# Order of the three block-inverse matmul groups inside the tensor engine's two visits per turn, in the heads stage

A Trainium2 kernel in raw Bass, reviewed for correctness before it was run.

## The reference

~~~python
import numpy as np
import jax
import jax.numpy as jnp
def _softmax(x, axis=-1):
    return jax.nn.softmax(x, axis=axis)
def _gelu(x):
    return jax.nn.gelu(x, approximate=True)
def _silu(x):
    return jax.nn.silu(x)
def _sigmoid(x):
    return jax.nn.sigmoid(x)
def _layernorm(x, axis=-1, eps=1e-05):
    m = jnp.mean(x, axis=axis, keepdims=True)
    v = jnp.var(x, axis=axis, keepdims=True)
    return (x - m) / jnp.sqrt(v + eps)
def _scatter_add(tgt, idx, src, axis=0):
    return tgt.at[idx].add(src)
def _segment_sum(src, seg, n):
    return jax.ops.segment_sum(src, seg, n)
kernel_name = 'mk_prb_d1_jaxref_r4_efdf30'
def setup_inputs(seed: int=0):
    np.random.seed(seed)
    _w = jnp.asarray
    def _L0_attn_setup():
        import jax, jax.numpy as jnp
        import numpy as np
        H = 16
        DK = 128
        DV = 128
        HID = 512
        KS = 4
        def _causal_dwconv(x, w, b):
            xc = jnp.transpose(x, (0, 2, 1))
            out = jax.lax.conv_general_dilated(xc, w[:, None, :], window_strides=(1,), padding=[(KS - 1, 0)], feature_group_count=xc.shape[1], dimension_numbers=('NCH', 'OIH', 'NCH'))
            out = out + b[None, :, None]
            return jnp.transpose(out, (0, 2, 1))
        def _forward(x, Wq, Wk, Wv, Wa, ba, Wb, bb, Wg, Wo, qcw, qcb, kcw, kcb, vcw, vcb, ln_w, ln_b):
            B, T, _ = x.shape
            q = jax.nn.silu(_causal_dwconv(x @ Wq, qcw, qcb))
            k = jax.nn.silu(_causal_dwconv(x @ Wk, kcw, kcb))
            v = jax.nn.silu(_causal_dwconv(x @ Wv, vcw, vcb))
            q = q.reshape(B, T, H, DK)
            k = k.reshape(B, T, H, DK) * DK ** (-0.5)
            v = v.reshape(B, T, H, DV)
            alpha = jax.nn.sigmoid(x @ Wa + ba)
            beta = jax.nn.sigmoid(x @ Wb + bb)
            qT = jnp.transpose(q, (1, 0, 2, 3))
            kT = jnp.transpose(k, (1, 0, 2, 3))
            vT = jnp.transpose(v, (1, 0, 2, 3))
            aT = jnp.transpose(alpha, (1, 0, 2))
            bT = jnp.transpose(beta, (1, 0, 2))
            def step(S, inps):
                qt, kt, vt, at, bt = inps
                Sk = jnp.einsum('bhvk,bhk->bhv', S, kt)
                err = Sk - vt
                S = at[..., None, None] * S - bt[..., None, None] * (err[..., None] * kt[:, :, None, :])
                ot = jnp.einsum('bhvk,bhk->bhv', S, qt)
                return (S, ot)
            S0 = jnp.zeros((B, H, DV, DK), x.dtype)
            _, oT = jax.lax.scan(step, S0, (qT, kT, vT, aT, bT))
            o = jnp.transpose(oT, (1, 0, 2, 3))
            mu = jnp.mean(o, axis=-1, keepdims=True)
            var = jnp.mean(jnp.square(o - mu), axis=-1, keepdims=True)
            o = (o - mu) * jax.lax.rsqrt(var + 1e-05) * ln_w + ln_b
            g = jax.nn.sigmoid(x @ Wg).reshape(B, T, H, DV)
            o = (o * g).reshape(B, T, H * DV)
            return o @ Wo
        key = jax.random.key(seed)
        ks = jax.random.split(key, 16)
        s = 0.02
        inp = {'x': jax.random.normal(ks[0], (4, 512, HID), jnp.float32), 'Wq': jax.random.normal(ks[1], (HID, H * DK), jnp.float32) * s, 'Wk': jax.random.normal(ks[2], (HID, H * DK), jnp.float32) * s, 'Wv': jax.random.normal(ks[3], (HID, H * DV), jnp.float32) * s, 'Wa': jax.random.normal(ks[4], (HID, H), jnp.float32) * s, 'ba': jnp.zeros((H,), jnp.float32), 'Wb': jax.random.normal(ks[5], (HID, H), jnp.float32) * s, 'bb': jnp.zeros((H,), jnp.float32), 'Wg': jax.random.normal(ks[6], (HID, H * DV), jnp.float32) * s, 'Wo': jax.random.normal(ks[7], (H * DV, HID), jnp.float32) * s, 'qcw': jax.random.normal(ks[8], (H * DK, KS), jnp.float32) * 0.3, 'qcb': jnp.zeros((H * DK,), jnp.float32), 'kcw': jax.random.normal(ks[9], (H * DK, KS), jnp.float32) * 0.3, 'kcb': jnp.zeros((H * DK,), jnp.float32), 'vcw': jax.random.normal(ks[10], (H * DV, KS), jnp.float32) * 0.3, 'vcb': jnp.zeros((H * DV,), jnp.float32), 'ln_w': jnp.ones((DV,), jnp.float32), 'ln_b': jnp.zeros((DV,), jnp.float32)}
        return inp
    _L0_attn_in = _L0_attn_setup()
    def _L0_ffn_setup():
        import jax, jax.numpy as jnp
        import numpy as np
        E, H, I, TOPK = (16, 512, 352, 4)
        B, S = (2, 256)
        key = jax.random.key(seed)
        ks = jax.random.split(key, 6)
        hidden_states = jax.random.normal(ks[0], (B, S, H), dtype=jnp.float32)
        topk_idx = jax.random.randint(ks[1], (B, S, TOPK), 0, E)
        topk_weight = jax.random.uniform(ks[2], (B, S, TOPK), dtype=jnp.float32) / TOPK
        gate_weight = jax.random.normal(ks[3], (E, I, H), dtype=jnp.float32) * (1.0 / np.sqrt(H))
        up_weight = jax.random.normal(ks[4], (E, I, H), dtype=jnp.float32) * (1.0 / np.sqrt(H))
        down_weight = jax.random.normal(ks[5], (E, H, I), dtype=jnp.float32) * (1.0 / np.sqrt(I))
        return {'hidden_states': hidden_states, 'topk_idx': topk_idx, 'topk_weight': topk_weight, 'gate_weight': gate_weight, 'up_weight': up_weight, 'down_weight': down_weight}
    _L0_ffn_in = _L0_ffn_setup()
    _d = {'L0_attn_x': _L0_attn_in['x'], 'L0_attn_Wq': _L0_attn_in['Wq'], 'L0_attn_Wk': _L0_attn_in['Wk'], 'L0_attn_Wv': _L0_attn_in['Wv'], 'L0_attn_Wa': _L0_attn_in['Wa'], 'L0_attn_ba': _L0_attn_in['ba'], 'L0_attn_Wb': _L0_attn_in['Wb'], 'L0_attn_bb': _L0_attn_in['bb'], 'L0_attn_Wg': _L0_attn_in['Wg'], 'L0_attn_Wo': _L0_attn_in['Wo'], 'L0_attn_qcw': _L0_attn_in['qcw'], 'L0_attn_qcb': _L0_attn_in['qcb'], 'L0_attn_kcw': _L0_attn_in['kcw'], 'L0_attn_kcb': _L0_attn_in['kcb'], 'L0_attn_vcw': _L0_attn_in['vcw'], 'L0_attn_vcb': _L0_attn_in['vcb'], 'L0_attn_ln_w': _L0_attn_in['ln_w'], 'L0_attn_ln_b': _L0_attn_in['ln_b'], 'L0_ffn_topk_idx': _L0_ffn_in['topk_idx'], 'L0_ffn_topk_weight': _L0_ffn_in['topk_weight'], 'L0_ffn_gate_weight': _L0_ffn_in['gate_weight'], 'L0_ffn_up_weight': _L0_ffn_in['up_weight'], 'L0_ffn_down_weight': _L0_ffn_in['down_weight']}
    _x0 = _d['L0_attn_x']
    _d['L0_attn_x'] = jax.random.normal(jax.random.fold_in(jax.random.key(seed), 1), (2, 2048, 512), dtype=_x0.dtype)
    del _x0
    return _d
def reference(L0_attn_x, L0_attn_Wq, L0_attn_Wk, L0_attn_Wv, L0_attn_Wa, L0_attn_ba, L0_attn_Wb, L0_attn_bb, L0_attn_Wg, L0_attn_Wo, L0_attn_qcw, L0_attn_qcb, L0_attn_kcw, L0_attn_kcb, L0_attn_vcw, L0_attn_vcb, L0_attn_ln_w, L0_attn_ln_b, L0_ffn_topk_idx, L0_ffn_topk_weight, L0_ffn_gate_weight, L0_ffn_up_weight, L0_ffn_down_weight):
    def _L0_attn_ref(x, Wq, Wk, Wv, Wa, ba, Wb, bb, Wg, Wo, qcw, qcb, kcw, kcb, vcw, vcb, ln_w, ln_b):
        import jax, jax.numpy as jnp
        import numpy as np
        H = 16
        DK = 128
        DV = 128
        HID = 512
        KS = 4
        def _causal_dwconv(x, w, b):
            xc = jnp.transpose(x, (0, 2, 1))
            out = jax.lax.conv_general_dilated(xc, w[:, None, :], window_strides=(1,), padding=[(KS - 1, 0)], feature_group_count=xc.shape[1], dimension_numbers=('NCH', 'OIH', 'NCH'))
            out = out + b[None, :, None]
            return jnp.transpose(out, (0, 2, 1))
        def _forward(x, Wq, Wk, Wv, Wa, ba, Wb, bb, Wg, Wo, qcw, qcb, kcw, kcb, vcw, vcb, ln_w, ln_b):
            B, T, _ = x.shape
            q = jax.nn.silu(_causal_dwconv(x @ Wq, qcw, qcb))
            k = jax.nn.silu(_causal_dwconv(x @ Wk, kcw, kcb))
            v = jax.nn.silu(_causal_dwconv(x @ Wv, vcw, vcb))
            q = q.reshape(B, T, H, DK)
            k = k.reshape(B, T, H, DK) * DK ** (-0.5)
            v = v.reshape(B, T, H, DV)
            alpha = jax.nn.sigmoid(x @ Wa + ba)
            beta = jax.nn.sigmoid(x @ Wb + bb)
            qT = jnp.transpose(q, (1, 0, 2, 3))
            kT = jnp.transpose(k, (1, 0, 2, 3))
            vT = jnp.transpose(v, (1, 0, 2, 3))
            aT = jnp.transpose(alpha, (1, 0, 2))
            bT = jnp.transpose(beta, (1, 0, 2))
            def step(S, inps):
                qt, kt, vt, at, bt = inps
                Sk = jnp.einsum('bhvk,bhk->bhv', S, kt)
                err = Sk - vt
                S = at[..., None, None] * S - bt[..., None, None] * (err[..., None] * kt[:, :, None, :])
                ot = jnp.einsum('bhvk,bhk->bhv', S, qt)
                return (S, ot)
            S0 = jnp.zeros((B, H, DV, DK), x.dtype)
            _, oT = jax.lax.scan(step, S0, (qT, kT, vT, aT, bT))
            o = jnp.transpose(oT, (1, 0, 2, 3))
            mu = jnp.mean(o, axis=-1, keepdims=True)
            var = jnp.mean(jnp.square(o - mu), axis=-1, keepdims=True)
            o = (o - mu) * jax.lax.rsqrt(var + 1e-05) * ln_w + ln_b
            g = jax.nn.sigmoid(x @ Wg).reshape(B, T, H, DV)
            o = (o * g).reshape(B, T, H * DV)
            return o @ Wo
        return _forward(x, Wq, Wk, Wv, Wa, ba, Wb, bb, Wg, Wo, qcw, qcb, kcw, kcb, vcw, vcb, ln_w, ln_b)
    def _L0_ffn_ref(hidden_states, topk_idx, topk_weight, gate_weight, up_weight, down_weight):
        import jax, jax.numpy as jnp
        import numpy as np
        E, H, I, TOPK = (16, 512, 352, 4)
        B, S = (2, 256)
        b, s, h = hidden_states.shape
        n_tokens = b * s
        topk = topk_idx.shape[-1]
        x = hidden_states.reshape(n_tokens, h)
        flat_expert = topk_idx.reshape(-1)
        flat_weight = topk_weight.reshape(-1).astype(hidden_states.dtype)
        perm = jnp.argsort(flat_expert)
        tok = jnp.repeat(jnp.arange(n_tokens), topk)[perm]
        xs = x[tok]
        group_sizes = jnp.bincount(flat_expert, length=E).astype(jnp.int32)
        gate = jax.lax.ragged_dot(xs, jnp.swapaxes(gate_weight, 1, 2), group_sizes)
        up = jax.lax.ragged_dot(xs, jnp.swapaxes(up_weight, 1, 2), group_sizes)
        h_act = jax.nn.silu(gate) * up
        down = jax.lax.ragged_dot(h_act, jnp.swapaxes(down_weight, 1, 2), group_sizes)
        w_sorted = flat_weight[perm]
        out = jnp.zeros((n_tokens, h), hidden_states.dtype).at[tok].add(down * w_sorted[:, None])
        return out.reshape(b, s, h)
    x = L0_attn_x
    xn = _layernorm(x, axis=-1)
    x = x + _L0_attn_ref(xn, L0_attn_Wq, L0_attn_Wk, L0_attn_Wv, L0_attn_Wa, L0_attn_ba, L0_attn_Wb, L0_attn_bb, L0_attn_Wg, L0_attn_Wo, L0_attn_qcw, L0_attn_qcb, L0_attn_kcw, L0_attn_kcb, L0_attn_vcw, L0_attn_vcb, L0_attn_ln_w, L0_attn_ln_b) + _L0_ffn_ref(xn, L0_ffn_topk_idx, L0_ffn_topk_weight, L0_ffn_gate_weight, L0_ffn_up_weight, L0_ffn_down_weight)
    return x
_drawn_inputs = setup_inputs
def setup_inputs(seed=0):
    import zlib
    import numpy as np
    out = dict(_drawn_inputs(seed))
    spreads = {'L0_attn_ba': (0.0, 0.8),
     'L0_attn_bb': (0.0, 0.765),
     'L0_attn_qcb': (0.0, 0.1),
     'L0_attn_kcb': (0.0, 0.1),
     'L0_attn_vcb': (0.0, 0.1),
     'L0_attn_ln_w': (1.0, 0.2),
     'L0_attn_ln_b': (0.0, 0.1)}
    factors = {}
    for name, (base, spread) in spreads.items():
        noise = np.random.default_rng([zlib.crc32(name.encode()), seed]).standard_normal(out[name].shape)
        drawn = base * np.exp(spread * noise) if base else spread * noise
        out[name] = jnp.asarray(drawn.astype(out[name].dtype))
    for name, factor in factors.items():
        out[name] = (out[name] * factor).astype(out[name].dtype)
    return out
~~~

## The kernel before

This version passed the check below.

Parts that the change does not touch are left out, as marked.

~~~python
from contextlib import ExitStack
import concourse.bass as bass
import concourse.mybir as mybir
F32 = mybir.dt.float32
F32R = mybir.dt.float32r
I32 = mybir.dt.int32
ALU = mybir.AluOpType
ACT = mybir.ActivationFunctionType
P = 128
B, T, HID = 2, 2048, 512
H, D = 16, 128
KS = 4
NT = B * T
KC = HID // P
C = 128
G = 4
GT = G * C
GROUPS = T // GT
NG = NT // GT
NH = B * H
E, I, TOPK = 16, 352, 4
IC = [(0, 128), (128, 128), (256, 96)]
S_K = float(D) ** -0.5
EPS = 1e-5
SB = 16
TB = 32
NB = P // SB
STEPS = 38
UNROLL = 3
CHAIN = {0: 0, 7: 1, 8: 2, 11: 3, 15: 4, 18: 5, 19: 6, 22: 7, 23: 8, 26: 9, 28: 10, 36: 11}
PIECES = [len(range(-(-48 * i // STEPS), -(-48 * (i + 1) // STEPS))) for i in range(STEPS)]
PJ_OF = [[0, 1, 2, 0], [1, 2, 0, 1], [2, 0, 1, 2], [0, 1, 2, 1]]
PJ_FREED = [[(1, 0), (1, 3), (1, 2), (0, 0)], [(1, 1), (1, 2), (1, 3), (0, 0)],
            [(1, 1), (1, 2), (1, 3), (0, 0)], [(1, 1), (1, 2), (1, 3), (0, 1)]]
A_AT, KT_AT, VT_AT, ON_TURN_AT, L_AT = 4, 1, 9, 22, 18
VISIT_AT = {20: 0, 1: 1}
SOLVE_AT = {34: (0, 1), 0: (1, 4), 3: (4, 6), 4: (6, 9), 7: (9, 11), 10: (11, 14), 12: (14, 15)}
T16P_AT, POW_AT, QG_AT, OG_AT, DIAG_AT, LC_AT = 12, 13, 24, 25, 22, 18
AT_AT, K_AT, T16_AT, TN64_AT, DECAY_AT, LT_AT = 7, 4, 18, 17, 7, 18
BN_AT, AGGR_AT, ON_AT = 4, 6, 20
YB_AT, TT_AT = 31, 3
CONV_AT = {8: (0, 0), 10: (0, 1), 14: (0, 2), 21: (1, 0), 22: (1, 1), 25: (1, 2), 26: (2, 0), 33: (2, 1), 34: (2, 2)}
VSILU_AT, GATE_AT, DIAGB_AT, VROWS_AT, KSILU_AT, QSILU_AT, OT_AT = 1, 23, 3, 10, 15, 35, 24
PLACE_AT = {32: (0, 1), 6: (2, 3)}
TN_PLACE_AT = 4
MT32_AT, TT64_AT, MT64_AT, TT128_AT = 26, 12, 35, 4
O_AT = {13: 0, 17: 1, 25: 2, 1: 3}
TAP_AT = {7: 0, 17: 1, 26: 2}
TILES, TILE0 = 6, 4
TILE_CUT_AT = {20: (0, 1), 26: (1, 1), 33: (2, 1), 4: (3, 0)}
TILE_AT = 2
CUT_AT = {(3, 13): 0, (3, 21): 1, (3, 28): 2, (0, 19): 3}
ROUND_E, ROUND_T, RING = 4, 11, 3
EXPERT_AT = {0: 2, 3: 3, 6: 4, 8: 5}
WO_AT, W_AT = {1: 0, 3: 1, 5: 2, 7: 3}, 9
SOLVE_PER = 2 * (SB - 1)
BUILT = 12
# ... lines 58 to 67 left out
def program(nc, x, Wq, Wk, Wv, Wab, bab, Wg, Wo, taps, ln_w, ln_b, topk_idx, topk_weight, gate_up, down, out):
    with ExitStack() as ctx:
        def sb(name, shape, dt=F32):
            return ctx.enter_context(nc.sbuf_tensor(name, shape, dt))
        xT_hi_d = nc.dram_tensor("xT_hi_d", (NG + GROUPS, P, KC, GT), F32, kind="Internal").ap()
        xT_lo_d = nc.dram_tensor("xT_lo_d", (NG + GROUPS, P, KC, GT), F32, kind="Internal").ap()
        alpha_d = nc.dram_tensor("alpha_d", (NG, H, GT), F32, kind="Internal").ap()
        beta_d = nc.dram_tensor("beta_d", (NG, H, GT), F32, kind="Internal").ap()
        gamma_d = nc.dram_tensor("gamma_d", (NG, H, G * (1 + C)), F32, kind="Internal").ap()
        scale_d = nc.dram_tensor("scale_d", (NG, H, GT), F32, kind="Internal").ap()
        oT_d = nc.dram_tensor("oT_d", (NH, P, T), F32, kind="Internal").ap()
        base_d = nc.dram_tensor("base_d", (P // SB, 2, SB, G * SB), F32, kind="Internal").ap()
        route_d = nc.dram_tensor("route_d", (E, GT), F32, kind="Internal").ap()
# ... lines 81 to 85 left out
        bank = [ctx.enter_context(nc.psum_tensor(f"bank{i}", [P, 512], F32)) for i in range(8)]
# ... lines 87 to 98 left out
def prepare(nc, bank, ident, pow_half, moe, x0, w_raw, w_cut, weights, inputs, xT_d, gates_d, route_d):
    x_rows, wo_rows, Wab, bab, topk_idx, topk_weight, gate_up, down = inputs
    xT_hi_d, xT_lo_d = xT_d
    GATE, UP, DOWN, PREP = bank[0], bank[1], bank[2:6], bank[6:8]
    TT = GT // P
    with ExitStack() as ctx:
        def sb(name, shape, dt=F32):
            return ctx.enter_context(nc.sbuf_tensor(name, shape, dt))
        def sem(name):
            return ctx.enter_context(nc.semaphore(name))
# ... lines 109 to 192 left out
        FINAL = E // ROUND_E - 1
# ... lines 194 to 317 left out
        def _(pool):
# ... lines 319 to 324 left out
            pool.iota(number[:], pattern=[[1, E]], base=0, channel_multiplier=0,
                      allow_small_or_imprecise_dtypes=True).then_inc(number_built, 1)
            def down_low(r, u):
                wait(pool, dn_hi_done, r * ROUND_T + u + 1)
                pool.tensor_tensor(dn_lo[:, slot(u)], dn_raw[:, slot(u)], dn_hi[:, slot(u)].bitcast(F32), ALU.subtract)\
                    .then_inc(dn_lo_done, 1)
            def deviation(g):
                wait(pool, veps_done, 2 * g + 2)
                pool.tensor_tensor(rstd[:], veps[:], pow_half[:], ALU.pow).then_inc(rstd_done, 1)
            def low(g, tiles):
                for i in tiles:
                    cols = slice(i * P, (i + 1) * P)
# ... lines 337 to 459 left out
        def _(act):
# ... lines 461 to 470 left out
            def take(g, tiles):
                for i in tiles:
# ... lines 473 to 479 left out
                    act.activation(xT[:, :, cols], tile, ACT.Copy)
                    act.activation(parts(g)[0][:, :, cols], tile, ACT.Copy).then_inc(hi_done, 1)
            def gates(g):
                wait(act, z_done, g + 1)
# ... lines 484 to 595 left out
def heads(nc, bank, ident, pow_half, xT_hi_d, xT_lo_d, gates_d, base_d, oT_d, x_hi, x_lo, w_raw, w_cut, weights, taps, ln_w, ln_b,
          x_rows, out_rows):
    NPROJ = len(weights)
    alpha_d, beta_d, gamma_d, scale_d = gates_d
    with ExitStack() as ctx:
        def sb(name, shape, dt=F32):
            return ctx.enter_context(nc.sbuf_tensor(name, shape, dt))
        def sem(name):
            return ctx.enter_context(nc.semaphore(name))
# ... lines 605 to 626 left out
        LT = sb("LT", [P, GROUPS, G, C])
# ... lines 628 to 637 left out
        MT = sb("MT", [P, G, 2 * TB])
        TT = sb("TT", [P, 3, G, C])
        AT = sb("AT", [P, 2, G, C])
        k_rows = sb("k_rows", [P, 2, G, D])
        v_rows = sb("v_rows", [P, 2, G, D])
        S = sb("S", [P, D])
        R = sb("R", [P, D])
# ... lines 645 to 653 left out
        PJ, WL, WH, TR, CO, OB = bank[0:3], bank[3], bank[4], bank[5], bank[6], bank[7][:, 0:D]
# ... lines 655 to 745 left out
        def chunk(c):
            return slice(c * C, (c + 1) * C)
        def quad(q):
            return slice(q * TB, (q + 1) * TB)
        def half(c):
            return c // 2
        def cut_head(hh, g):
# ... lines 753 to 759 left out
        def _(sp):
# ... lines 761 to 777 left out
            def load_beta(hh, g):
                q = g % 2
                sp.dma_start(beta[:, q], gate_row(beta_d, hh, g).rearrange("o (c p) -> p (o c)", p=P),
                             allow_slow_non_contiguous=True).then_inc(beta_loaded[q], 16)
            def load_gamma(hh, g):
                q = g % 2
                sp.dma_start(gamma[:, q].rearrange("p c t -> p (c t)"),
                             gate_row(gamma_d, hh, g).to_broadcast([P, G * (1 + C)])).then_inc(gamma_loaded[q], 16)
            def load_scale(hh, g):
                q = g % 2
                sp.dma_start(scale[:, q], gate_row(scale_d, hh, g).rearrange("o (c p) -> p (o c)", p=P),
                             allow_slow_non_contiguous=True).then_inc(scale_loaded[q], 16)
            def spread(hh, g, d):
                at = counter(hh, g)
                for half in range(2):
                    if half == 0:
                        sp.wait_ge(lc_done, at(1, d + 1))
                    sp.dma_start(base_d[:, half], Lc[:].rearrange("p c t -> p (c t)")).then_inc(base_stored, 16)
                sp.wait_ge(base_stored, at(32, d + 1))
                row = SB * G * SB
# ... lines 798 to 800 left out
            def load_tile(j):
                cols = slice((TILE0 + j) * P, (TILE0 + j + 1) * P) if j < TILES else slice(0, P)
                for i in range(NPROJ):
                    sp.wait_ge(wlo_done, (NH + j - 2) * NPROJ + i + 1)
                    sp.dma_start(w_raw[:, i], oT[0, :, KC * i:KC * i + KC, cols]).then_inc(w_loaded[i], 16)
            def load_xt(j):
                sp.dma_start(conv[j % 3][:, 0:GT], x_rows[(TILE0 + j) * P:(TILE0 + j + 1) * P, :]).then_inc(xt_loaded[j % 3], 16)
# ... lines 808 to 810 left out
            def next_tiles(tile):
# ... lines 812 to 819 left out
                if 0 < tile < TILES - 2:
                    sp.wait_ge(y_stored[(tile - 1) % 3], 16 * ((tile - 1) // 3 + 1))
                    load_xt(tile + 2)
            def turn(hh, g, x_next=None, b_next=1, after_next=True, tile=None):
                at = counter(hh, g)
                after = (hh, g + 1) if g < 3 else (hh + 1, 0)
# ... lines 826 to 909 left out
        def _(pool):
# ... lines 911 to 928 left out
            for base, step, mult in ((-SB, -TB, 1), (TB - 1, TB, -1)):
                pool.affine_select(out=part, in_=part, compare_op=ALU.is_ge, fill=0.0, base=base,
                                   pattern=[[step, P // TB], [0, SB]], channel_multiplier=mult).then_inc(built, 1)
                n += 1
                pool.wait_ge(built, n)
# ... lines 934 to 940 left out
            pool.wait_ge(compact_built, 2)
            def turn(pool, hh, g, n, chain, late, mid, inv, proj, ln, tile=None):
                at = counter(hh, g)
                par, cur = (g + 1) % 2, g % 2
                for s in range(STEPS):
# ... lines 946 to 960 left out
                    if proj and s == LC_AT:
                        pool.wait_ge(diag_done, at(4, 5))
                        pool.tensor_tensor(diag, diag, same_c[:].rearrange("p (c t) -> p c t", c=1)
                                           .to_broadcast([P, G, TB]), ALU.mult).then_inc(masked, 1)
                        wait(pool, solve_done, at(SOLVE_PER, 4))
                        pool.wait_ge(masked, at(1, 5))
                        pool.tensor_tensor(Lc[:], diag[:, :, 0:SB], diag[:, :, SB:TB], ALU.add).then_inc(lc_done, 1)
                    if inv and s == T16P_AT:
                        pool.wait_ge(solve_done, at(SOLVE_PER, 4))
                        wait(pool, mid_done, at(2, 2))
                        wait(pool, placed, at(4, 2))
                        pool.tensor_tensor(TTb[:, par].rearrange("p c (q t) -> p c q t", t=SB),
                                           Tc[:].rearrange("p c (o t) -> p c o t", o=1).to_broadcast([P, G, TB // SB, SB]),
                                           same_c[:].rearrange("p (c q t) -> p c q t", c=1, t=SB)
                                           .to_broadcast([P, G, TB // SB, SB]), ALU.mult).then_inc(t16_done, 1)
                    if ln and s == POW_AT:
                        pool.wait_ge(veps_done, at(1, 0))
                        pool.tensor_tensor(rstd[:], veps[:], pow_half[:], ALU.pow).then_inc(rstd_done, 1)
                    if late and s == QG_AT:
                        pool.wait_ge(silu_done, at(3, 1, 2))
                        pool.wait_ge(gamma_loaded[par], row_loads(hh, g + 1))
                        wait(pool, chain_done, at(12, 0))
                        pool.tensor_tensor(q_gamma[:, par].rearrange("p (c t) -> p c t", c=G),
                                           qT[:, (n + 1) % 3].rearrange("p (c t) -> p c t", c=G),
                                           gamma[:, par, :, 1:1 + C], ALU.mult).then_inc(q_gamma_done, 1)
                    if ln and s == OG_AT:
                        pool.wait_ge(oT_done, at(1, 0))
# ... lines 988 to 999 left out
        def _(dve):
# ... lines 1001 to 1011 left out
            dve.wait_ge(compact_built, 2)
            def turn(dve, hh, g, n, chain, late, mid, inv, proj, ln, tile=None):
                at = counter(hh, g)
                par, cur = (g + 1) % 2, g % 2
                for s in range(STEPS):
# ... lines 1017 to 1036 left out
                    if ln and s == K_AT:
                        dve.wait_ge(stats_done, at(4, 0))
                    if late and s == K_AT:
                        dve.wait_ge(k_turned, at(1, 2))
                        m = G - 1 if g == 2 else G
                        dve.tensor_tensor(k_rows[:, par, 0:m], TR[:, 0:m * D].rearrange("p (c d) -> p c d", c=m),
                                          decay[:, (n + 1) % 3, 0:m, C:C + 1].to_broadcast([P, m, D]), ALU.mult).then_inc(k_done, 1)
                    if chain and s in CHAIN:
                        k = CHAIN[s]
                        c, r = k // 3, k % 3
                        if r == 0 and not (g == 0 and c == 0):
                            dve.wait_ge(chain_done, at(12, 0, k + 1))
                            if c == (1 if g == 0 else 0):
                                dve.wait_ge(v_done, at(1, 1))
                                dve.wait_ge(scale_loaded[cur], row_loads(hh, g))
                            dve.scalar_tensor_tensor(out=R[:], in0=CO[:, 0:D], scalar=scale[:, cur, c:c + 1],
                                                     in1=v_rows[:, cur, c], op0=ALU.mult, op1=ALU.add)\
                               .then_inc(r_done, 2 if g == 0 and c == 1 else 1)
                        if r == 2:
# ... lines 1056 to 1062 left out
                            else:
                                dve.scalar_tensor_tensor(out=S[:], in0=S[:], scalar=gamma[:, cur, c, C:C + 1],
                                                         in1=CO[:, 2 * D:3 * D], op0=ALU.mult, op1=ALU.add)\
                                   .then_inc(s_done, 1)
                    if inv and s == T16_AT:
                        dve.wait_ge(t16_done, at(1, 4))
                        wait(dve, mid_done, at(2, 1, 1))
                        wait(dve, tn_placed, at(2, 2))
                        dve.transpose(Tnb[:, par], TTb[:, par]).then_inc(tn_done, 1)
                    if inv and s == YB_AT:
                        dve.wait_ge(step_done, at(2, 3, 1))
                        dve.tensor_tensor(Yb[:], WL[:, 0:G * TB].rearrange("p (c t) -> p c t", c=G),
                                          mask_c[:].rearrange("p (c t) -> p c t", c=1).to_broadcast([P, G, TB]),
                                          ALU.mult).then_inc(yb_done, 1)
                    if mid and s == TT_AT:
                        dve.wait_ge(step_done, at(2, 3))
                        dve.tensor_tensor(TTb[:, cur], TTb[:, cur], WL[:, 0:G * TB].rearrange("p (c t) -> p c t", c=G),
                                          ALU.subtract).then_inc(tt_done, 1)
                        dve.wait_ge(tt_done, at(1, 3))
                        dve.transpose(Tnb[:, cur], TTb[:, cur]).then_inc(tn_done, 1)
                    if ln and s == AGGR_AT:
                        for c in range(G):
# ... lines 1085 to 1087 left out
                    if ln and s == ON_AT:
                        dve.wait_ge(rstd_done, at(1, 0))
                        wait(dve, o_turned, at(1, -1))
                        for c in range(G):
                            dve.tensor_scalar(on[:, c], o[:, (g - 1) % 2, c], mv[:, c, 0:1], rstd[:, c:c + 1],
                                              ALU.subtract, ALU.mult).then_inc(on_done, 1)
                    if late and s == TN64_AT:
                        dve.wait_ge(tt64_done, at(4, 1, 2))
                        wait(dve, late_done, at(2, 0, 1))
                        dve.transpose(Tn64[TB:2 * TB, :, 0:TB], TT[0:TB, (n + 1) % 3, :, TB:2 * TB]).then_inc(tn64_done, 1)
                    if proj and s in CONV_AT:
                        i, j = CONV_AT[s]
                        if j == 0:
                            dve.wait_ge(tap_done, at(3, 4, i + 1))
                        else:
                            dve.wait_ge(conv_done, at(9, 4, 3 * i + j))
                        to = slice(KS - 2 - j, KS - 2 - j + GT)
                        dve.scalar_tensor_tensor(out=conv[i][:, to], in0=PJ[PJ_OF[g][i]][:],
                                                 scalar=tap[:, i, j + 1:j + 2], in1=conv[i][:, to],
                                                 op0=ALU.mult, op1=ALU.add).then_inc(conv_done, 1)
                    if proj and s == DECAY_AT:
                        dve.wait_ge(alpha_loaded[cur], row_loads(hh, g + 4))
                        dve.wait_ge(diag_b_done, at(1, 5))
                        wait(dve, k_done, at(1, 2))
                        wait(dve, at_done, at(1, 2))
                        for c in range(G):
                            last = dve.tensor_tensor_scan(decay[:, (n + 4) % 3, c, 1:1 + C], alpha[:, cur, chunk(c)],
                                                          diag_b[:, c], 0.0, ALU.mult, ALU.add)
                        last.then_inc(decay_done, 1)
                    if proj and s == LT_AT:
                        dve.wait_ge(l_done, at(1, 5))
                        dve.wait_ge(decay_done, at(1, 5))
                        wait(dve, late_done, at(2, 0, 1))
                        wait(dve, diag_done, at(4, 1))
                        dve.scalar_tensor_tensor(out=LT[:, g], in0=TR[:].rearrange("p (c t) -> p c t", c=G),
                                                 scalar=S_K * S_K, in1=decay[:, (n + 4) % 3, :, 0:C], op0=ALU.mult, op1=ALU.mult)\
                           .then_inc(lt_done, 1)
            turns(dve, turn)
        @block.scalar
        def _(act):
# ... lines 1128 to 1130 left out
            act.wait_ge(built, BUILT)
            def turn(act, hh, g, n, chain, late, mid, inv, proj, ln, tile=None):
                at = counter(hh, g)
                par, cur = (g + 1) % 2, g % 2
                w64 = WH[:, 0:GT // 4].rearrange("p (c t) -> p c t", c=G // 2)
                w32 = WH[:, GT // 2:GT // 2 + GT // 8].rearrange("p (c t) -> p c t", c=G // 2)
                for s in range(STEPS):
                    if s == VSILU_AT and inv:
                        act.wait_ge(conv_done, at(9, 4))
                        wait(act, v_turned, at(1, 1))
# ... lines 1141 to 1144 left out
                        act.activation(gT[:, (n + 3) % 6], PJ[PJ_OF[(g + 3) % 4][3]][:], ACT.Tanh, scale=0.5)\
                           .then_inc(tanh_done, 1)
                    if s == GATE_AT and inv:
                        act.wait_ge(tanh_done, at(1, 4))
                        act.activation(gT[:, (n + 3) % 6], gT[:, (n + 3) % 6], ACT.Copy, scale=0.5, bias=0.5)\
                           .then_inc(gate_done, 1)
                    if proj and s == DIAGB_AT:
                        act.wait_ge(beta_loaded[cur], row_loads(hh, g + 4))
                        wait(act, decay_done, at(1, 4))
                        for c in range(G):
                            last = act.activation(diag_b[:, c], ident[:, 0], ACT.Copy, scale=beta[:, cur, c:c + 1])
                        last.then_inc(diag_b_done, 1)
                    if proj and s == DIAG_AT:
                        act.wait_ge(lt_done, at(1, 5))
                        wait(act, masked, at(1, 4))
                        for q in range(P // TB):
                            act.activation(diag[quad(q)], LT[quad(q), g, :, quad(q)], ACT.Copy).then_inc(diag_done, 1)
                    if mid and s in PLACE_AT:
                        act.wait_ge(tt_done, at(1, 3))
                        wait(act, chain_done, at(12, 0))
                        for q in PLACE_AT[s]:
                            act.activation(TT[quad(q), (n + 2) % 3, :, quad(q)], TTb[quad(q), cur], ACT.Copy).then_inc(placed, 1)
                    if late and s == TN_PLACE_AT:
                        wait(act, late_done, at(2, 0, 1))
                        act.wait_ge(tn_done, at(2, 2))
                        for q in (0, 1):
                            act.activation(Tn64[quad(q), :, quad(q)], Tnb[quad(q), par], ACT.Copy).then_inc(tn_placed, 1)
                    if mid and s == MT32_AT:
                        act.wait_ge(mid_done, at(2, 2, 1))
                        if late:
                            act.wait_ge(late_done, at(2, 1, 1))
                        for u in (1, 3):
                            for odd in range(2):
                                act.activation(MT32[quad(u), odd::2], w32[quad(u - odd)], ACT.Copy).then_inc(mt32_done, 1)
                    if late and s == TT64_AT:
                        act.wait_ge(mid_done, at(2, 2))
                        if chain:
                            act.wait_ge(late_done, at(2, 1))
                        for u in (0, 2):
                            for odd in range(2):
                                act.activation(TT[quad(u), (n + 1) % 3, odd::2, quad(u + 1)], w32[quad(u + odd)], ACT.Copy,
                                               scale=-1.0).then_inc(tt64_done, 1)
                    if late and s == MT64_AT:
                        act.wait_ge(late_done, at(2, 1, 1))
                        for odd in range(2):
                            rows = slice(0, 64) if odd else slice(64, 128)
                            act.activation(MT[64:128, odd::2], w64[rows], ACT.Copy).then_inc(mt64_done, 1)
                    if chain and s == TT128_AT:
                        act.wait_ge(late_done, at(2, 1))
                        for odd in range(2):
                            rows = slice(64, 128) if odd else slice(0, 64)
                            act.activation(TT[0:64, n % 3, odd::2, 64:128], w64[rows], ACT.Copy, scale=-1.0)\
                               .then_inc(tt128_done, 1)
                    if chain and s in CHAIN and CHAIN[s] % 3 == 1:
                        k = CHAIN[s]
                        act.wait_ge(chain_done, at(12, 0, k + 1))
                        act.activation(Wc[:], CO[:, D:2 * D], ACT.Copy, scale=S_K).then_inc(w_done, 1)
                    if s in O_AT and (chain if O_AT[s] < 3 else ln):
                        c, back = O_AT[s], 1 if O_AT[s] == 3 else 0
                        act.wait_ge(out_done, at(4, -back, c + 1))
# ... lines 1205 to 1207 left out
                    if proj and s in TAP_AT:
# ... lines 1209 to 1217 left out
                        act.activation(conv[i][:, KS - 1:], PJ[PJ_OF[g][i]][:], ACT.Copy, scale=tap[:, i, 0:1])\
                           .then_inc(tap_done, 1)
                    if late and s == VROWS_AT:
                        act.wait_ge(v_turned, at(1, 2))
                        wait(act, r_done, at(4, 0))
                        act.activation(v_rows[:, par], TR[:].rearrange("p (c d) -> p c d", c=G), ACT.Copy)\
                           .then_inc(v_done, 1)
                    if proj and s == KSILU_AT:
# ... lines 1226 to 1254 left out
        def _(pe):
            def turn(pe, hh, g, n, chain, late, mid, inv, proj, ln, tile=None):
                at = counter(hh, g)
                par, cur = (g + 1) % 2, g % 2
                sent = [0]
                def bank_waits(i):
# ... lines 1261 to 1276 left out
                                pe.wait_ge(wlo_done, hh * NPROJ + (i + 1))
                        a, b = ((w_hi, x_hi[g]), (w_hi, x_lo[g]), (w_lo, x_hi[g]))[part]
                        last = pe.matmul(dst, a[:, i, k], b[:, k], start=(j == 0), stop=(j == 3 * KC - 1))
                        if j == 3 * KC - 1:
                            last.then_inc(proj_done, 1)
                def out_some(pieces):
                    for _ in range(pieces):
                        i, j = divmod(sent[0], 3 * KC)
                        k, part = divmod(j, 3)
                        sent[0] += 1
                        if j == 0:
                            if i == 0:
                                wait(pe, y_done, tile - 2)
                                pe.wait_ge(conv_done, (NH * GROUPS - 1) * 9 + (9 if tile else 3))
                                if tile:
                                    pe.wait_ge(tanh_done, NH * GROUPS)
                            pe.wait_ge(x_loaded[i], (B + 1) * 32)
                            pe.wait_ge(wlo_done, (NH + tile - 1) * NPROJ + (i + 1))
                        a, b = ((w_hi, x_hi[i]), (w_hi, x_lo[i]), (w_lo, x_hi[i]))[part]
                        last = pe.matmul(PJ[tile % 3][:], a[:, i, k], b[:, k], start=(i == 0 and j == 0),
                                         stop=(i == NPROJ - 1 and j == 3 * KC - 1))
                        if j == 3 * KC - 1:
                            last.then_inc(proj_done, 1)
                def visit_waits(v):
                    if v == 0 and inv:
                        pe.wait_ge(tn_done, at(2, 3, 1))
                        if late:
                            pe.wait_ge(at_done, at(1, 2))
                    if v == 0 and mid:
                        pe.wait_ge(tn_done, at(2, 3))
                    if v == 0 and late:
                        pe.wait_ge(tt64_done, at(4, 2))
                        pe.wait_ge(tn64_done, at(1, 2))
                        pe.wait_ge(tn_placed, at(2, 2))
                        wait(pe, tt128_done, at(2, 1))
                    if v == 1 and mid:
                        pe.wait_ge(yb_done, at(1, 3))
                    if v == 1 and late:
                        pe.wait_ge(mt32_done, at(4, 2))
                        pe.wait_ge(tt_done, at(1, 2))
                    if v == 1 and chain:
                        pe.wait_ge(mt64_done, at(2, 1))
                        pe.wait_ge(placed, at(4, 1))
                        pe.wait_ge(tt64_done, at(4, 1))
                def visit(v):
                    if inv if v == 0 else mid:
                        for c in range(G):
                            for q in range(P // TB):
                                w = WL[quad(q), c * TB:(c + 1) * TB]
                                if v == 0:
                                    last = pe.matmul(w, LT[quad(q), (g + 3) % 4, c, quad(q)], Tnb[quad(q), par, c],
                                                     start=True, stop=True)
                                else:
                                    last = pe.matmul(w, Yb[quad(q), c], TTb[quad(q), cur, c], start=True, stop=True)
                        last.then_inc(step_done, 1)
                    if mid if v == 0 else late:
                        for c in range(G):
                            cols = slice(GT // 2 + half(c) * TB, GT // 2 + half(c) * TB + TB)
                            for u in (0, 2):
                                lo, hi = quad(u), quad(u + 1)
                                if v == 0:
                                    last = pe.matmul(WH[lo if c % 2 else hi, cols], LT[lo, (g + 2) % 4, c, hi],
                                                     Tnb[lo, cur, c], start=True, stop=True)
                                else:
                                    last = pe.matmul(WH[hi if c % 2 else lo, cols], MT32[hi, c], TTb[hi, par, c],
                                                     start=True, stop=True)
                        last.then_inc(mid_done, 1)
                    if late if v == 0 else chain:
                        low, high = slice(0, 64), slice(64, 128)
                        for c in range(G):
                            cols = slice(half(c) * 64, half(c) * 64 + 64)
                            if v == 0:
                                last = pe.matmul(WH[low if c % 2 else high, cols], LT[low, (g + 1) % 4, c, high], Tn64[:, c],
                                                 start=True, stop=True)
                            else:
                                last = pe.matmul(WH[high if c % 2 else low, cols], MT[high, c], TT[high, n % 3, c, high],
                                                 start=True, stop=True)
                        last.then_inc(late_done, 1)
                def chain_step(k):
                    c, r = divmod(k, 3)
                    first, final = g == 0 and c == 0, g == 3 and c == 3
                    if r == 0 and not first:
                        pe.wait_ge(s_done, at(4, 0, c + 1))
                        pe.matmul(CO[:, 0:D], kT[:, n % 6, chunk(c)], S[:], start=True, stop=True).then_inc(chain_done, 1)
                    if r == 1:
                        if c == 0:
                            pe.wait_ge(tt128_done, at(2, 1))
                            pe.wait_ge(tt64_done, at(4, 1))
                            pe.wait_ge(placed, at(4, 1))
                        if first:
                            pe.wait_ge(v_done, at(1, 1))
                            pe.matmul(CO[:, D:2 * D], TT[:, n % 3, c], v_rows[:, cur, c], start=True, stop=True)\
                              .then_inc(chain_done, 2)
                        else:
                            pe.wait_ge(r_done, at(4, 0, c + 1))
                            pe.matmul(CO[:, D:2 * D], TT[:, n % 3, c], R[:], start=True, stop=True)\
                              .then_inc(chain_done, 2 if final else 1)
                            if c == 0:
                                pe.wait_ge(q_gamma_done, at(1, 1))
                            wait(pe, o_copied, at(4, 0, c))
                            pe.matmul(OB[:], q_gamma[:, cur, chunk(c)], S[:], start=True, stop=False)
                    if r == 2:
                        pe.wait_ge(w_done, at(4, 0, c + 1))
                        if not final:
                            if c == 0:
                                pe.wait_ge(k_done, at(1, 1))
                            pe.matmul(CO[:, 2 * D:3 * D], k_rows[:, cur, c], Wc[:], start=True, stop=True)\
                              .then_inc(chain_done, 1)
                        if c == 0:
                            pe.wait_ge(at_done, at(1, 1))
                        if first:
                            wait(pe, o_copied, at(4, 0, c))
                        pe.matmul(OB[:], AT[:, cur, c], Wc[:], start=first, stop=True).then_inc(out_done, 1)
                for s in range(STEPS):
                    if late and s == A_AT:
                        pe.wait_ge(silu_done, at(3, 1, 2))
                        if mid:
                            pe.wait_ge(tt_done, at(1, 3))
                        for c in range(G):
                            last = pe.matmul(WL[:, chunk(c)], kT[:, (n + 1) % 6, chunk(c)], qT[:, (n + 1) % 3, chunk(c)],
                                             start=True, stop=True)
                        last.then_inc(a_done, 1)
                    if s in VISIT_AT:
# ... lines 1400 to 1408 left out
                    if tile is not None and tile < TILES:
                        out_some(PIECES[s] - 1)
                    if chain and s in CHAIN:
                        chain_step(CHAIN[s])
                    if late and s == KT_AT:
                        if inv:
                            pe.wait_ge(lt_done, at(1, 4))
                        wait(pe, oT_done, at(1, -1))
                        for c in range(G - 1 if g == 2 else G):
                            last = pe.transpose(TR[:, chunk(c)], kT[:, (n + 1) % 6, chunk(c)], ident[:, 0])
                        last.then_inc(k_turned, 1)
                    if late and s == VT_AT:
                        pe.wait_ge(silu_done, at(3, 2))
                        pe.wait_ge(k_done, at(1, 2))
# ... lines 1423 to 1425 left out
                    if proj and s == L_AT:
                        pe.wait_ge(silu_done, at(3, 4, 1))
                        if late:
                            pe.wait_ge(v_done, at(1, 2))
                        elif inv:
                            pe.wait_ge(lt_done, at(1, 4))
                        for c in range(G):
                            k = kT[:, (n + 4) % 6, chunk(c)]
                            last = pe.matmul(TR[:, chunk(c)], k, k, start=True, stop=True)
                        last.then_inc(l_done, 1)
                    if ln and s == ON_TURN_AT:
                        pe.wait_ge(on_done, at(4, 0))
                        if proj:
                            pe.wait_ge(lt_done, at(1, 5))
                        elif late:
                            pe.wait_ge(v_done, at(1, 2))
                        wait(pe, oT_done, at(1, -1))
# ... lines 1443 to 1446 left out
def project(nc, bank, moe, x_rows, oT_d, wo_hi, wo_lo, w_raw, w_cut, out_rows):
    DONE = TILES // 2
    with ExitStack() as ctx:
        def sb(name, shape, dt=F32):
            return ctx.enter_context(nc.sbuf_tensor(name, shape, dt))
        def sem(name):
            return ctx.enter_context(nc.semaphore(name))
# ... lines 1454 to 1469 left out
        PAIRS = NT // P // 2 - DONE
        MOE_PAIRS = GT // P // 2
        block = ctx.enter_context(nc.Block())
        @block.sync
        def _(sp):
# ... lines 1475 to 1477 left out
            def turn(j, b, i, begun=False):
                for q in range(2):
# ... lines 1480 to 1483 left out
                    sp.dma_start(x_t[:, q], x_rows[bass.ds(b * T + i * (2 * P) + q * P, P), :]).then_inc(x_loaded[q], 16)
            turn(0, 0, 0, begun=True)
            turn(1, 0, 1)
            with sp.Fori(MOE_PAIRS, T // P // 2 - DONE) as j:
# ... lines 1488 to 1513 left out
        def _(dve):
# ... lines 1515 to 1535 left out
            with dve.Fori(MOE_PAIRS, PAIRS - 1) as j:
                turn(j)
            turn(PAIRS - 1, last=True)
        @block.tensor
        def _(pe):
# ... lines 1541 to 1552 left out
def kernel(**inputs):
# ... lines 1554 to 1573 left out
    for name, v in laid.items():
        v = np.ascontiguousarray(v)
        arrays[f"in_{name}"] = v
        args[name] = nc.dram_tensor(f"in_{name}", v.shape, _mybir.dt.from_np(v.dtype), kind="ExternalInput").ap()
    args["out"] = nc.dram_tensor("out_0", laid["x"].shape, F32, kind="ExternalOutput").ap()
# ... lines 1579 to 1582 left out
~~~

## The change

Each turn of the heads pipeline makes two tensor-engine visits, and each visit advances up to three groups of the triangular block inverse: the 32-wide step, the 64-wide merge and the 128-wide merge. The change issues them oldest first: the `late_done` group, then `mid_done`, then `step_done`. The 128-wide merge feeds the `TT128_AT` copy that the state chain waits on, so its result is available sooner. The matmuls, operands, destinations and increment counts stay the same.

~~~diff
--- before.py
+++ after.py
@@ -1318,18 +1318,19 @@
                         pe.wait_ge(mt64_done, at(2, 1))
                         pe.wait_ge(placed, at(4, 1))
                         pe.wait_ge(tt64_done, at(4, 1))
                 def visit(v):
-                    if inv if v == 0 else mid:
+                    if late if v == 0 else chain:
+                        low, high = slice(0, 64), slice(64, 128)
                         for c in range(G):
-                            for q in range(P // TB):
-                                w = WL[quad(q), c * TB:(c + 1) * TB]
-                                if v == 0:
-                                    last = pe.matmul(w, LT[quad(q), (g + 3) % 4, c, quad(q)], Tnb[quad(q), par, c],
-                                                     start=True, stop=True)
-                                else:
-                                    last = pe.matmul(w, Yb[quad(q), c], TTb[quad(q), cur, c], start=True, stop=True)
-                        last.then_inc(step_done, 1)
+                            cols = slice(half(c) * 64, half(c) * 64 + 64)
+                            if v == 0:
+                                last = pe.matmul(WH[low if c % 2 else high, cols], LT[low, (g + 1) % 4, c, high], Tn64[:, c],
+                                                 start=True, stop=True)
+                            else:
+                                last = pe.matmul(WH[high if c % 2 else low, cols], MT[high, c], TT[high, n % 3, c, high],
+                                                 start=True, stop=True)
+                        last.then_inc(late_done, 1)
                     if mid if v == 0 else late:
                         for c in range(G):
                             cols = slice(GT // 2 + half(c) * TB, GT // 2 + half(c) * TB + TB)
                             for u in (0, 2):
@@ -1340,19 +1341,18 @@
                                 else:
                                     last = pe.matmul(WH[hi if c % 2 else lo, cols], MT32[hi, c], TTb[hi, par, c],
                                                      start=True, stop=True)
                         last.then_inc(mid_done, 1)
-                    if late if v == 0 else chain:
-                        low, high = slice(0, 64), slice(64, 128)
+                    if inv if v == 0 else mid:
                         for c in range(G):
-                            cols = slice(half(c) * 64, half(c) * 64 + 64)
-                            if v == 0:
-                                last = pe.matmul(WH[low if c % 2 else high, cols], LT[low, (g + 1) % 4, c, high], Tn64[:, c],
-                                                 start=True, stop=True)
-                            else:
-                                last = pe.matmul(WH[high if c % 2 else low, cols], MT[high, c], TT[high, n % 3, c, high],
-                                                 start=True, stop=True)
-                        last.then_inc(late_done, 1)
+                            for q in range(P // TB):
+                                w = WL[quad(q), c * TB:(c + 1) * TB]
+                                if v == 0:
+                                    last = pe.matmul(w, LT[quad(q), (g + 3) % 4, c, quad(q)], Tnb[quad(q), par, c],
+                                                     start=True, stop=True)
+                                else:
+                                    last = pe.matmul(w, Yb[quad(q), c], TTb[quad(q), cur, c], start=True, stop=True)
+                        last.then_inc(step_done, 1)
                 def chain_step(k):
                     c, r = divmod(k, 3)
                     first, final = g == 0 and c == 0, g == 3 and c == 3
                     if r == 0 and not first:
~~~

## The check

The check is the build for the chip, then a run in the instruction-level simulator with its race detector on. The run must end, and the outputs must be finite and agree with the reference within bounds. The ways it can end:

A. it passes
B. a data race: two accesses to the same memory (SBUF, PSUM or DRAM) that nothing orders, a PSUM bank conflict among them
C. a semaphore race: a wait that different increments can meet, or an increment or clear that is not ordered with a wait and can change what the wait sees
D. deadlock or hang: instructions wait on each other for ever, whether the build finds the cycle, the simulator stops, or the run times out
E. NaN or inf turns up in an output or on the way
F. wrong values: finite, but they differ from the reference by more than the check allows
G. a read of memory that was never written or still holds another tile's data, or an access out of bounds
H. the build refuses the kernel: no space, an operand or instruction that the hardware rules do not allow, or a check of the builder such as low-precision accumulation
I. the chip stops the program with an error

## The review, before the run

Notation: with n the turn, `at(a, b, c)` reads as a·(n+b)+c. This agrees with every producer and consumer pair shown. `VISIT_AT = {20: 0, 1: 1}`, so each turn runs v=1 at s=1 and v=0 at s=20. All of `visit_waits(v)` is taken to precede the matmuls.

**What the order used to imply.** PE finishes matmuls in order. Formerly `late_done` implied that the same visit's mid and step groups had finished. Now `step_done` implies everything and `late_done` implies nothing about mid or step. Each consumer needs checking.

**WL (bank 3).** Only step and the A matmul write it.
- The DVE read at `YB_AT` waits `step_done, at(2, 3, 1)`, and the one at `TT_AT` waits `step_done, at(2, 3)`. These waits are now stronger. Safe.
- The A matmul rewrites WL after `pe.wait_ge(tt_done, at(1, 3))`, and visit 0 does so after `at_done`. Unchanged.

**SBUF operands.**
- `LT[:, g]` is rewritten after `late_done` ≥ 2n+1. That slot's last reader is the late group of turn n-1. The mid and step of that visit read slots n+1 and n+2. Safe.
- `TTb[:, par]` is rewritten after `mid_done` ≥ 2n+4. The step now issued after it reads `TTb[..., cur]`, the other slot. Safe.
- `Tnb[:, par]` at `T16_AT` waits `mid_done, at(2, 1, 1)`. The step behind it in turn n-1 reads the other parity. Safe.
- Tn64, MT, MT32 and Yb are each guarded by the semaphore of the group that reads them. Safe.

**WH (bank 4).** Late writes columns 0–127 and mid writes columns 256–319. Both groups cover all four quadrants, and ACT reads the bank in four places.
- `MT32_AT` (26) waits `mid_done, at(2, 2, 1)` and, if late, `late_done, at(2, 1, 1)`. Safe in either order. The second wait covers columns this copy does not read, so the design guards the whole bank.
- `TT64_AT` (12) waits `mid_done, at(2, 2)` and, if chain, `late_done`. Safe.
- `MT64_AT` (35) waits only `late_done, at(2, 1, 1)`. ACT already waited for that visit's `mid_done` at s=26 whenever mid is true. If mid is false, visit 0 has no mid matmuls. Safe.
- `TT128_AT` (4) waits only `act.wait_ge(late_done, at(2, 1))`, that is 2n+2, raised by visit 1 of the same turn. When late also holds, PE now continues with eight mid matmuls into `WH[hi if c % 2 else lo, cols]`. ACT may meanwhile read `w64[rows]` from partitions 0–63 and then 64–127.

**Can another wait close the `TT128_AT` gap?** Visible ACT waits from s=1 to s=4 are `conv_done, at(9, 4)`, `v_turned, at(1, 1)`, `out_done` of the previous turn, `beta_loaded`, `decay_done, at(1, 4)`, `late_done, at(2, 0, 1)` and `tn_done, at(2, 2)`. The last is 2n+4, while this turn's transpose at `TT_AT` raises 2n+6. None follows this turn's mid group. The first that would is `PLACE_AT` at s=6 through `tt_done`, and later `TT64_AT` at s=12. Both are too late.

The bytes are disjoint but bank and quadrants are shared. The Trainium skill's PSUM page says a TensorE write and a ScalarE access to one bank and quadrant collide even at disjoint columns, with no hardware stall. ACT has other work before s=4, so real overlap may be rare, but no semaphore orders the pair. It arises from the first turn with both chain and late, n=0, where the wait is `late_done` ≥ 2.

**Other classes.**
- No wait sits between the groups, so no new cycle appears.
- Counts per visit are unchanged and PE is still the only incrementer.
- Shapes and `start=True, stop=True` are unchanged. A later start clears written bits, not data, as it did in the old order.
- Numerics are identical.

Least trusted place: the `TT128_AT` read of WH against the mid matmuls of visit 1. The remaining doubt is whether a bank-level overlap of disjoint columns is reported, or a hidden line adds a wait.

A 0.13, B 0.80, C 0.02, D 0.02, E 0.005, F 0.01, G 0.005, H 0.005, I 0.005

Forecast: B

## The result

The version failed with a data race.

~~~text
PsumBankConflict: PSUM bank conflict (core 0): Activation READ(bank4) and the earlier PE WRITE(bank4) both use PSUM bank 4, partitions 0-31, and nothing orders them: the earlier instruction is PE instruction #2088 and engine Activation is only synchronized with PE instructions through #2083. Two engines may not access one 2048-byte PSUM bank within the same 32-partition quadrant at the same time, reads included and whether or not their bytes overlap (here partitions 0-31 on PE and 0-63 on Activation): the bank is one single-ported RAM per partition and the hardware does not arbitrate. On trn2 the NEFF runs to completion and NRT reports TRAINIUM_NC_ERROR_TYPE_PSUM_COLLISION (NRT_EXEC_COMPLETED_WITH_ERR, code 1004), a colliding read can return corrupted data and a colliding Activation or DVE write is mostly dropped; measured for every pairing of a PE write, an Activation read or write and a DVE read or write in one block, clean across quadrants and across banks. Order the two with a semaphore wait, or put them on different banks. (neuron-cc's scheduler fences such pairs, in a pass concourse does not run; Tile serializes the accesses to each PSUM bank.)
Prior Instruction I-13228 :  PE Matmult out=[dt.float32@bank4_set+288:[[512, 32], [1, 32]]] in=[dt.float32@TTb_set+8384:[[256, 32], [1, 32]], dt.float32@MT32_set+4160:[[128, 32], [1, 32]]] start_tensor_calc=True stop_tensor_calc=True tile_size=(32, 32) tile_position=(32, 0) 
Current Instruction I-10282 : ACT Activation wait:S[late_done]>=2 out=[dt.float32@TT_set+64:[[1536, 64], [256, 2], [1, 64]]] in=[dt.float32@bank4_set:[[512, 64], [1, 128]], 0, -1, 0] func=ActivationFunctionType.Copy  update:S[tt128_done]++1
~~~

## The repair

A later version passed the same check. Against the failing version:

~~~diff
--- before.py
+++ after.py
@@ -1165,38 +1165,38 @@
                         for q in PLACE_AT[s]:
                             act.activation(TT[quad(q), (n + 2) % 3, :, quad(q)], TTb[quad(q), cur], ACT.Copy).then_inc(placed, 1)
                     if late and s == TN_PLACE_AT:
                         wait(act, late_done, at(2, 0, 1))
                         act.wait_ge(tn_done, at(2, 2))
                         for q in (0, 1):
                             act.activation(Tn64[quad(q), :, quad(q)], Tnb[quad(q), par], ACT.Copy).then_inc(tn_placed, 1)
                     if mid and s == MT32_AT:
                         act.wait_ge(mid_done, at(2, 2, 1))
-                        if late:
-                            act.wait_ge(late_done, at(2, 1, 1))
                         for u in (1, 3):
                             for odd in range(2):
                                 act.activation(MT32[quad(u), odd::2], w32[quad(u - odd)], ACT.Copy).then_inc(mt32_done, 1)
                     if late and s == TT64_AT:
                         act.wait_ge(mid_done, at(2, 2))
-                        if chain:
-                            act.wait_ge(late_done, at(2, 1))
                         for u in (0, 2):
                             for odd in range(2):
                                 act.activation(TT[quad(u), (n + 1) % 3, odd::2, quad(u + 1)], w32[quad(u + odd)], ACT.Copy,
                                                scale=-1.0).then_inc(tt64_done, 1)
                     if late and s == MT64_AT:
                         act.wait_ge(late_done, at(2, 1, 1))
+                        if mid:
+                            act.wait_ge(mid_done, at(2, 2, 1))
                         for odd in range(2):
                             rows = slice(0, 64) if odd else slice(64, 128)
                             act.activation(MT[64:128, odd::2], w64[rows], ACT.Copy).then_inc(mt64_done, 1)
                     if chain and s == TT128_AT:
                         act.wait_ge(late_done, at(2, 1))
+                        if late:
+                            act.wait_ge(mid_done, at(2, 2))
                         for odd in range(2):
                             rows = slice(64, 128) if odd else slice(0, 64)
                             act.activation(TT[0:64, n % 3, odd::2, 64:128], w64[rows], ACT.Copy, scale=-1.0)\
                                .then_inc(tt128_done, 1)
                     if chain and s in CHAIN and CHAIN[s] % 3 == 1:
                         k = CHAIN[s]
                         act.wait_ge(chain_done, at(12, 0, k + 1))
                         act.activation(Wc[:], CO[:, D:2 * D], ACT.Copy, scale=S_K).then_inc(w_done, 1)
                     if s in O_AT and (chain if O_AT[s] < 3 else ln):
~~~

## Which parts matter

Each of these was run through the same check:

- only the part of the repair at lines 1174 to 1175 (from `if late:`) of the failing version: failed with a data race, as before
- only the part of the repair at lines 1181 to 1182 (from `if chain:`) of the failing version: failed with a data race, as before
- only the part of the repair at lines 1189 to 1189 (from `for odd in range(2):`) of the failing version: failed with a data race, as before
- only the part of the repair at lines 1194 to 1194 (from `for odd in range(2):`) of the failing version: passed the check

## Why

**The fault.** The copy at `TT128_AT` reads `w64`, which is columns 0–127 of WH (bank 4), behind one wait on the merge matmuls: `act.wait_ge(late_done, at(2, 1))`. In the earlier order, visit 1 issued the mid group before the late group. PE matmuls complete in program order, so `late_done` then vouched for the mid writes as well.

The change puts the mid group after `last.then_inc(late_done, 1)`. Those eight matmuls write `WH[hi if c % 2 else lo, cols]`, columns 256–319 of the same bank, and `late_done` no longer says anything about them.

**The message, counted out.**
- The ACT instruction waits `late_done>=2`. Since `at(2, 1)` is 2n + 2, this is n = 0. It reads 128 columns from partition 0 over 64 partitions, so it is the `odd = 0` copy, `rows = slice(0, 64)`.
- The PE instruction writes `bank4_set+288`. Column 288 is 256 + 32, so `half(c)` is 1. Partitions 0–31 with `tile_position=(32, 0)` give u = 0 and an even c, hence c = 2. `MT32_set+4160` is 32·128 + 64, which again is c = 2. Reading MT32 makes it the visit 1 mid group.
- The group runs c = 0..3 with u = 0, 2, so c = 2, u = 0 is its fifth matmul. If it is #2088, the group begins at #2084, and #2083 is the last late matmul, the one that raises `late_done`. This matches "only synchronized with PE instructions through #2083".

The columns are disjoint, 0–127 against 288–319. The conflict is over bank and quadrant, not bytes.

No other visible ACT wait closes the gap by s = 4. `tn_done, at(2, 2)` asks for 2n + 4, while this turn's transpose at `TT_AT` brings the count to 2n + 6. That wait therefore rests on the turn before.

**The repair.** The lines that cure it are `if late:` and `act.wait_ge(mid_done, at(2, 2))` under `TT128_AT`. This part alone passed the check. At n = 0 it asks for `mid_done` ≥ 4, and exactly this visit's mid group brings the count to 4. The guard is exact, because visit 1 issues mid matmuls only when `late` holds. The wait is a real ordering: both groups that write WH in the visit have completed before ACT reads. The next late group is already held by `wait(pe, tt128_done, at(2, 1))`. The price is that the copy now waits for the mid group too; no run shown measures this.

The other three parts each failed alone with a data race, as before.
- The wait added under `MT64_AT` repeats `mid_done, at(2, 2, 1)`, which ACT already passed at `MT32_AT` (s = 26, before s = 35).
- The `late_done` waits removed under `MT32_AT` and `TT64_AT` became redundant, since `mid_done` now follows `late_done` in each visit. Keeping them did no harm in the run that passed.

Restoring the old group order would also remove the conflict, since that version passed.

**Not settled.** The message shows an unordered pair. It does not show how often the two accesses would overlap in time.

## On a chip

Yes, if the accesses overlap: the Trainium skill's PSUM page reports that a TensorE write and a ScalarE access on one bank and quadrant, disjoint columns included, raised `PSUM_COLLISION` (status 1004), and that colliding reads mostly got wrong data. The copy fills part of `TT`, which the state chain multiplies by, so corrupted elements could reach the output. Whether the two overlap in time on hardware in this kernel is not run.

## The review in hindsight

The review was right, down to the turn, the wait value and the two engines. The deciding step was its opening question, what a count used to imply: "Now `step_done` implies everything and `late_done` implies nothing about mid or step." It then went through all four ACT reads of WH.

It did not stop at the weak wait under `TT128_AT`. It listed the other visible ACT waits from s = 1 to s = 4 and showed with 2n + 4 against 2n + 6 that `tn_done` could not help. It also treated disjoint columns in one bank as a conflict, which the tool message confirms.

Its finding that `MT64_AT` was already covered by the wait at s = 26 agrees with the runs of parts: the wait added there did not cure the race alone, and the one under `TT128_AT` did. No real flaw shows.

## What to carry to other kernels

When groups of instructions on one in-order engine change places, list every wait on the groups' semaphores and ask what each count used to imply about its neighbours. A group moved behind an increment is no longer covered by it. Guard PSUM by bank and quadrant: each matmul group writing a reader's bank and quadrant must be ordered with the read, either finished before it or held until after it, even when that group writes other columns. A wait elsewhere on the reading engine helps only if it comes earlier in that engine's order and its value cannot be reached before the same trip's moved group has finished.
